# A change to a kernel

A Trainium2 kernel in raw Bass. Each change is traced through the code before it is run; then its result is given, and at the end why.

## The inputs

From the reference program:

~~~python
kernel_name = 'mk_prb_d2_jaxref_r8_58c9eb'
~~~

The reference program's inputs, by name, type and shape:

~~~text
L0_attn_hidden_states: float32 [2, 1024, 128]
L0_attn_q_w: float32 [768, 128]
L0_attn_k_w: float32 [768, 128]
L0_attn_v_w: float32 [192, 128]
L0_attn_a_w: float32 [6, 128]
L0_attn_b_w: float32 [6, 128]
L0_attn_g_w: float32 [192, 128]
L0_attn_o_w: float32 [128, 192]
L0_attn_conv_q_w: float32 [768, 4]
L0_attn_conv_k_w: float32 [768, 4]
L0_attn_conv_v_w: float32 [192, 4]
L0_attn_A_log: float32 [6]
L0_attn_dt_bias: float32 [6]
L0_attn_norm_weight: float32 [192]
L0_ffn_Wqkv: float32 [6, 128, 3072]
L0_ffn_q_scale: float32 [6, 64]
L0_ffn_k_scale: float32 [6, 64]
L0_ffn_Wo: float32 [6, 1024, 128]
L0_ffn_ln_g: float32 [6, 128]
L0_ffn_ln_b: float32 [6, 128]
L0_ffn_W1: float32 [6, 128, 682]
L0_ffn_b1: float32 [6, 682]
L0_ffn_W2: float32 [6, 341, 128]
L0_ffn_b2: float32 [6, 128]
L1_attn_Wq: float32 [128, 128]
L1_attn_bq: float32 [128]
L1_attn_Wk: float32 [128, 128]
L1_attn_bk: float32 [128]
L1_attn_Wv: float32 [128, 128]
L1_attn_bv: float32 [128]
L1_attn_Wo: float32 [128, 128]
L1_attn_bo: float32 [128]
L1_ffn_col_emb: float32 [16, 128]
L1_ffn_gate_w1: float32 [128, 64]
L1_ffn_gate_b1: float32 [64]
L1_ffn_gate_w2: float32 [64, 16]
L1_ffn_gate_b2: float32 [16]
L1_ffn_W_cols: float32 [16, 128, 32]
L1_ffn_b_cols: float32 [16, 32]
L1_ffn_proj_w: float32 [512, 128]
L1_ffn_proj_b: float32 [128]
L1_ffn_ln_g: float32 [128]
L1_ffn_ln_b: float32 [128]
~~~

## The kernel

This version passes the check below. Parts that the changes do not touch are left out, as marked.

~~~python
from contextlib import ExitStack
import numpy as np
import concourse.bass as bass
from concourse import mybir
F32 = mybir.dt.float32
BF16 = mybir.dt.bfloat16
I32 = mybir.dt.int32
ALU = mybir.AluOpType
ACT = mybir.ActivationFunctionType
AX = mybir.AxisListType.X
P = 128
BATCH, SEQ, D = 2, 1024, 128
# ... lines 13 to 18 left out
    def sb(name, shape, dt=F32):
        return ctx.enter_context(nc.sbuf_tensor(name, shape, dt))
# ... lines 21 to 32 left out
def rsqrt(eng, y, x, tmp, low, shift, done, n, tick):
    def step(ins, k):
        ins.then_inc(done, 1)
        eng.wait_ge(done, n + k)
        eng.sem_inc(tick, 1)
    step(eng.tensor_scalar(x, x, shift, low, ALU.add, ALU.max), 1)
    step(eng.tensor_scalar(y.bitcast(I32), x.bitcast(I32), -0.5, float(0x5F3759DF), ALU.mult, ALU.add), 2)
    step(eng.tensor_scalar(x, x, -0.5, None, ALU.mult), 3)
    for i in range(3):
# ... lines 42 to 44 left out
        last = eng.tensor_tensor(y, tmp, y, ALU.mult)
        if i < 2:
            step(last, 4 * i + 7)
    last.then_inc(done, 1)
def normalise(nc, x, xn, xnT, ident, tag):
    GT = 4
    with ExitStack() as ctx:
        sb, ps, sem = buffers(nc, ctx)
        st = sb(tag + "_st", [P, NT, 6])
        mv = sb(tag + "_mv", [P, NT, 2])
# ... lines 55 to 61 left out
        def _(dve):
# ... lines 63 to 65 left out
            for t in range(NT):
                dve.bn_aggr(mv[:, t, :], st[:, t, :]).then_inc(mv_rdy, 1)
            dve.wait_ge(mv_rdy, NT)
            for g in range(NT // GT):
                s = slice(GT * g, GT * g + GT)
                dve.tensor_tensor(xn[:, s, :], x[:, s, :], mv[:, s, 0:1].to_broadcast([P, GT, D]), ALU.subtract).then_inc(centred, 1)
            dve.wait_ge(rs_rdy, RSQRT_STEPS)
            for g in range(NT // GT):
                s = slice(GT * g, GT * g + GT)
                dve.wait_ge(centred, g + 1)
                dve.tensor_tensor(xn[:, s, :], xn[:, s, :],
                                  rstd[:, s].rearrange("p (t o) -> p t o", o=1).to_broadcast([P, GT, D]), ALU.mult).then_inc(xn_rdy, 1)
        @block.gpsimd
        def _(pool):
            pool.wait_ge(mv_rdy, NT)
            rsqrt(pool, rstd[:], mv[:, :, 1], tmp[:], 0.0, 1e-5, rs_rdy, 0, tick)
        @block.tensor
        def _(pe):
            for g in range(NT // GT):
# ... lines 85 to 87 left out
                for k in range(GT):
                    mm = pe.transpose(tp[g % 2][:, k, :], xn[:, GT * g + k, :], ident[:])
# ... lines 90 to 96 left out
def gated_delta(nc, x, xn, ident, identb, dram):
    with ExitStack() as ctx:
        sb, ps, sem = buffers(nc, ctx)
# ... lines 100 to 108 left out
        with ExitStack() as first:
# ... lines 110 to 116 left out
            normalise(nc, x, xn, lambda t, n: xnT[:, t // TB, KCONV - 1 + P * (t % TB):KCONV - 1 + P * (t % TB + n)], ident, "n0")
# ... lines 118 to 120 left out
GH, HK, HV, KCONV = 6, 128, 32, 4
KD, VD = GH * HK, GH * HV
# ... lines 123 to 128 left out
def delta_inputs(nc, ident, xnT, qT, kT, vT, gate, beta, rinv, decay, dram):
    beta, logdecay = beta
    with ExitStack() as ctx:
        sb, ps, sem = buffers(nc, ctx)
# ... lines 133 to 235 left out
        def _(act):
            act.wait_ge(init, 1)
            with act.Fori(0, BATCH) as b:
# ... lines 239 to 260 left out
                for c in range(2):
                    last = act.activation(ssqT[:, bass.ds(b, 1), 512 * c:512 * c + 512].rearrange("p a t -> p (a t)"),
                                          norms[c][0:2 * GH, :], ACT.Copy)
                last.then_inc(norm_rdy, 1)
# ... lines 265 to 278 left out
        def _(dve):
# ... lines 280 to 282 left out
            for i in range(2):
                last = dve.memset(raw[i][:, 0:KCONV - 1], 0.0)
            last.then_inc(init, 1)
# ... lines 286 to 308 left out
            def step(ins):
                nonlocal steps
                steps += 1
                ins.then_inc(gate_step, 1)
                dve.wait_ge(gate_step, steps)
            def over(row):
                return row[:].rearrange("p (o h) -> p o h", o=1).to_broadcast([P, NT, GH])
# ... lines 316 to 336 left out
        def _(pool):
# ... lines 338 to 341 left out
            pool.tensor_scalar(rinv[:, 0:GH, :], rinv[:, 0:GH, :], float(HK) ** -0.5, None, ALU.mult).then_inc(rinv_rdy, 1)
            pool.wait_ge(rinv_rdy, 1)
def delta_chunks(nc, spare, ident, identb, qT, kT, vT, gate, beta, logdecay, rinv, decay, dram):
    with ExitStack() as ctx:
        sb, ps, sem = buffers(nc, ctx)
# ... lines 347 to 405 left out
        def _(pe):
            pe.wait_ge(const_ld, 48)
            pe.wait_ge(init, 1)
            with pe.Fori(0, TB) as i:
# ... lines 410 to 426 left out
                for b in two:
                    pe.wait_ge(kT_rdy[b], i * 2 + 1)
                    pe.wait_ge(m1_rdy[b], i + 1)
                    for h0, hn in ((0, 4), (4, 2)):
                        pe.matmul(heads(g0[b])[:, h0:h0 + hn, :], identb[:],
                                  causal[:].rearrange("p (o t) -> p o t", o=1).to_broadcast([P, hn, P]),
# ... lines 433 to 528 left out
        def _(dve):
            def across(small, n):
                return small.rearrange("p (h o) -> p h o", o=1).to_broadcast([P, GH, n])
# ... lines 532 to 539 left out
            with dve.Fori(0, TB) as i:
# ... lines 541 to 560 left out
                for b in two:
                    dve.wait_ge(mt_rdy[b], i + 1)
                    dve.wait_ge(atm_rdy[b], i * LEVELS + 1)
                    dve.tensor_tensor(invT[b][:], ident[:].rearrange("p (o t) -> p o t", o=1).to_broadcast([P, GH, P]),
                                      atm[0][b][:], ALU.subtract).then_inc(tt0_rdy[b], 1)
                for l in range(1, LV):
                    for b in two:
                        dve.wait_ge(w_done[b], i * LV + l)
                        changed = columns(inv[b][:], l, 0)
                        dve.tensor_tensor(changed, changed, blocked(half_heads(g1[b]), l), ALU.subtract).then_inc(t_rdy[b], 1)
                for b in two:
                    dve.wait_ge(w_done[b], i * LV + LV)
                    changed = invT[b][0:P // 2, :, P // 2:P]
                    dve.tensor_tensor(changed, changed, half_heads(g1[b])[0:P // 2], ALU.subtract).then_inc(ttf_rdy[b], 1)
                small = lambda x: x.rearrange("p a h -> p (a h)")
                for b in two:
# ... lines 577 to 583 left out
                    dve.tensor_tensor(rhs[b][:], bv[b], rhs[b][:], ALU.subtract).then_inc(rhs_step[b], 1)
# ... lines 585 to 606 left out
        def _(pool):
            def across(small):
                return small.rearrange("p a h -> p (a h)").rearrange("p (h o) -> p h o", o=1).to_broadcast([P, GH, P])
            def over(mask):
                return mask.rearrange("p (o t) -> p o t", o=1).to_broadcast([P, GH, P])
# ... lines 612 to 641 left out
def delta_outputs(nc, x, ident, og, dram):
    with ExitStack() as ctx:
        sb, ps, sem = buffers(nc, ctx)
        nw = sb("o_nw", [P, VD])
        wo = sb("o_wo", [P, len(VB), D])
        sq = [sb(f"o_sq{i}", [P, VD]) for i in range(2)]
# ... lines 648 to 662 left out
        def _(act):
            act.dma_start(x[:], dram["x"].rearrange("(t p) d -> p t d", p=P)).then_inc(x_ld, 16)
            for t in range(NT):
                if t >= 2:
                    act.wait_ge(ms_rdy, t - 1)
                act.activation(sq[t % 2][:], og[:, t, :], ACT.Square, scale=float(VD) ** -0.5, accum_out=ms[:, t:t + 1]).then_inc(ms_rdy, 1)
            for t in range(NT):
                act.wait_ge(tp_done, t + 1)
                for c, (c0, cn) in enumerate(VB):
                    last = act.activation(oT[t % 2][0:cn, c, :], tp[t % 2][0:cn, P * c:P * c + P], ACT.Copy)
                last.then_inc(oT_rdy, 1)
# ... lines 674 to 715 left out
def pack_delta_weights(q_w, k_w, v_w, a_w, b_w, g_w, o_w, conv_q_w, conv_k_w, conv_v_w):
# ... lines 717 to 722 left out
    return (w_qkv, w_abg, np.ascontiguousarray(conv.reshape(NBLK, P, KCONV).transpose(1, 0, 2)),
            np.ascontiguousarray(wo.reshape(len(VB), P, D).transpose(1, 0, 2)))
DEPTH, HEADS, DH, WIN = 6, 16, 64, 32
INNER = HEADS * DH
DFF = int(D * 4 * 2 / 3)
HP = HEADS // 2
NWIN = P // WIN
FB = [(0, 128), (128, 128), (256, DFF - 256)]
C_QKV, C_V, C_WO = 0, 2 * INNER, 3 * INNER
C_W1 = C_WO + HP * D
C_W2 = C_W1 + 2 * DFF
C_B1 = C_W2 + len(FB) * D
C_LN = C_B1 + 2 * len(FB)
C_B2 = C_LN + 2
NWC = C_B2 + 1
WPARTS = [(0, 1300), (1300, 2600), (2600, 3900), (3900, NWC)]
TILES = DEPTH * NT
GT = 4
GROUPS = TILES // GT
FIRST_SLOT, LAST_SLOT = -3, TILES + 5
RN = 2 * HEADS + GT
NEWTON = 11
def group_at(n, offset):
    k, r = divmod(n - 5 - offset, GT)
    return k if r == 0 and 0 <= k < GROUPS else None
def vw_loads(m):
    return 8 if m % TB else 6
VW_TOTAL = [sum(vw_loads(i) for i in range(m + 1)) * 16 for m in range(TILES)]
def local_layers(nc, x, h0, ident, identb, dram):
    with ExitStack() as ctx:
        sb, ps, sem = buffers(nc, ctx)
        H = sb("l_H", [P, BATCH, SEQ + 1])
        wts = [sb(f"l_wts{i}", [P, NWC]) for i in range(2)]
        scales = [sb(f"l_scales{i}", [P, 4, DH]) for i in range(2)]
        tab = [sb(f"l_tab{i}", [P, 4, TB, DH]) for i in range(2)]
        maskb = sb("l_maskb", [P, 2, 2 * WIN], BF16)
        sq = sb("l_sq", [P, 2, 512])
# ... lines 760 to 765 stand in the diff
        qT = [sb(f"l_qT{i}", [P, HP, P]) for i in range(2)]
        kT = sb("l_kT", [P, HP, WIN + 2 * P])
        vn = [sb(f"l_vn{i}", [P, 2, 512]) for i in range(2)]
        vw = [sb(f"l_vw{i}", [P, NWIN, 512]) for i in range(2)]
        mx = sb("l_mx", [P, HEADS])
        rs = sb("l_rs", [P, HEADS])
        sd = [sb(f"l_sd{i}", [P, HEADS, 2 * WIN]) for i in range(2)]
        pn = sb("l_pn", [P, HP, 2, 2 * WIN])
        pT = sb("l_pT", [P, HP, P])
        oT = sb("l_oT", [P, HP, P])
        xt = sb("l_xt", [P, GT, D])
        st = sb("l_st", [P, GT, 6])
        mv = sb("l_mv", [P, GT, 2])
        xn = sb("l_xn", [P, GT, D])
        xnT = sb("l_xnT", [P, 512])
        gl = sb("l_gl", [P, 3, 512])
        u = sb("l_u", [P, 3, 512])
        edge = sb("l_edge", [P, 1])
        last_h = sb("l_last_h", [P, 512])
        A = [ps(f"l_A{i}", [P, 512]) for i in range(2)]
        S = ps("l_S", [P, HEADS, 2 * WIN])
        T = [ps(f"l_T{i}", [P, 512]) for i in range(2)]
        O = [ps(f"l_O{i}", [P, 512]) for i in range(2)]
        const_ld = sem("l_const_ld")
        w_ld = [sem(f"l_w_ld{i}") for i in range(2)]
        tab_ld = [sem(f"l_tab_ld{i}") for i in range(2)]
        init = sem("l_init")
        h0_done, h0_rdy = sem("l_h0_done"), sem("l_h0_rdy")
        tab_rdy = sem("l_tab_rdy")
        pq_done, sq_rdy, ss_rdy, rope_rdy, rot_rdy = (sem("l_" + s) for s in ("pq_done", "sq_rdy", "ss_rdy", "rope_rdy", "rot_rdy"))
        rn_step, rn_rdy, qk_rdy, qkT_done, qkT_rdy, kc_rdy = (sem("l_" + s) for s in (
            "rn_step", "rn_rdy", "qk_rdy", "qkT_done", "qkT_rdy", "kc_rdy"))
        s_done, mx_rdy, sd_rdy, e_rdy, rs_sum, rs_rdy, p_rdy = (sem("l_" + s) for s in (
            "s_done", "mx_rdy", "sd_rdy", "e_rdy", "rs_sum", "rs_rdy", "p_rdy"))
        v_done, v_rdy, vw_rdy = (sem("l_" + s) for s in ("v_done", "v_rdy", "vw_rdy"))
        pT_done, pT_rdy, pv_done, oT_rdy, y_done, h_rdy = (sem("l_" + s) for s in (
# ... lines 802 to 821 left out
        def _(sp):
# ... lines 823 to 825 left out
            def tables(layer):
                sp.dma_start(tab[layer % 2][:], dram["l_tables"]).then_inc(tab_ld[layer % 2], 16)
                sp.dma_start(scales[layer % 2][:].rearrange("p a d -> p (a d)"),
                             dram["l_scales"][layer:layer + 1].broadcast_to([P, 4 * DH])).then_inc(tab_ld[layer % 2], 16)
            def spread_values(m):
# ... lines 831 to 836 left out
                for e in range(2):
                    r = DH * e
                    if m % TB:
                        sp.dma_start(vw[p][r:r + WIN, 0, :], vn[1 - p][P - WIN:P, e, :]).then_inc(vw_rdy, 16)
                    sp.dma_start(vw[p][r + WIN:r + DH, 0, :], vn[p][0:WIN, e, :]).then_inc(vw_rdy, 16)
                    sp.dma_start(vw[p][r:r + DH, 2, :], vn[p][WIN:WIN + DH, e, :]).then_inc(vw_rdy, 16)
                    if e == 0:
                        sp.dma_start(vw[p][r:r + DH, 3, :], vn[p][DH:P, e, :]).then_inc(vw_rdy, 16)
                    else:
                        sp.dma_start(vw[p][r:r + DH, 1, :], vn[p][0:DH, e, :]).then_inc(vw_rdy, 16)
# ... lines 847 to 855 left out
            for n in range(FIRST_SLOT, LAST_SLOT + 1):
                layer, t = n // NT + 1, n % NT
                if n >= NT and t == 0 and layer < DEPTH:
                    sp.wait_ge(rope_rdy, 4 * n)
                    tables(layer)
                if n >= NT and 6 <= t < 10 and layer < DEPTH:
# ... lines 862 to 866 left out
        def _(pe):
            def project(m, j):
# ... lines 869 to 877 left out
                if i >= 2:
                    pe.wait_ge(sq_rdy, i - 1)
                    pe.wait_ge(rope_rdy, i - 1)
                pe.matmul(A[j % 2][:], cols(m), w_of(m)[:, C_QKV + 512 * j:C_QKV + 512 * j + 512],
                          start=True, stop=True).then_inc(pq_done, 1)
            def project_v(m):
                for e in range(2):
# ... lines 885 to 888 left out
                    pe.matmul(O[e][:], cols(m), w_of(m)[:, C_V + 512 * e:C_V + 512 * e + 512],
                              start=True, stop=True).then_inc(v_done, 1)
            def masks(m):
                pe.wait_ge(sd_rdy, m)
                for e in range(2):
                    pe.matmul(S[:, HP * e:HP * e + HP, :], identb[:],
                              maskb[:, (1 if m % TB == 0 else 0):(2 if m % TB == 0 else 1), :].to_broadcast([P, HP, 2 * WIN]),
                              start=True, stop=False, skip_group_check=True)
            def scores(m, pairs):
# ... lines 898 to 902 left out
                for pair in pairs:
                    for wd in range(NWIN):
                        for e in range(2):
                            r = slice(DH * e, DH * e + DH)
                            last = pe.matmul(S[WIN * wd:WIN * wd + WIN, HP * e + pair, :],
                                             qT[p][r, pair, WIN * wd:WIN * wd + WIN],
                                             kT[r, pair, P * p + WIN * wd:P * p + WIN * wd + 2 * WIN],
                                             start=False, stop=True, skip_group_check=True)
                if pairs[-1] == HP - 1:
                    last.then_inc(s_done, 1)
            def turn_probs(m, half):
                if half == 0:
                    pe.wait_ge(p_rdy, m + 1)
                    if m >= 1:
                        pe.wait_ge(h_rdy, m)
                elif m + 1 < TILES:
                    pe.wait_ge(qkT_rdy, 4 * (m + 1) + 4)
                for i in range(4):
                    last = pe.transpose(T[half][:, P * i:P * i + P], pn[:, 4 * half + i, :, :].rearrange("p e k -> p (e k)"), ident[:])
                last.then_inc(pT_done, 1)
            def values(m):
                p, n = m % 2, m + 1
                pe.wait_ge(pT_rdy, 2 * m + 2)
                pe.wait_ge(vw_rdy, VW_TOTAL[m])
                pe.wait_ge(v_rdy, 2 * min(n, TILES - 1) + 2)
                if n == TILES:
                    pe.wait_ge(oT_rdy, 2 * m)
                if group_at(n, 1) is not None:
                    pe.wait_ge(x_rdy, group_at(n, 1) + 1)
                if group_at(n, 2) is not None:
                    pe.wait_ge(xnT_rdy, group_at(n, 2) + 1)
                if group_at(n, 3) is not None:
                    pe.wait_ge(gl_rdy, 3 * group_at(n, 3) + 3)
                    pe.wait_ge(u_rdy, 3 * group_at(n, 3) + 1)
                if group_at(n, 4) is not None:
# ... lines 938 to 954 stand in the diff
            def turn_qk(m, c):
                pe.wait_ge(qk_rdy, 4 * m + c + 1)
                if c < 2:
                    if m >= 2:
                        pe.wait_ge(pT_rdy, 2 * (m - 2) + c + 1)
                    elif m == 1:
                        pe.wait_ge(qkT_rdy, c + 3)
                else:
                    pe.wait_ge(qkT_rdy, 4 * m + c - 1)
                for i in range(4):
                    last = pe.transpose(T[c % 2][:, P * i:P * i + P], qk[:, c, P * i:P * i + P], ident[:])
                last.then_inc(qkT_done, 1)
            def output(m):
                pe.wait_ge(oT_rdy, 2 * m + 2)
                if m + 2 < TILES:
                    pe.wait_ge(qkT_rdy, 4 * (m + 2) + 3)
                else:
                    pe.wait_ge(pT_rdy, 2 * m + 1)
                for pair in range(HP):
                    last = pe.matmul(T[0][:, 0:P], w_of(m)[:, C_WO + D * pair:C_WO + D * pair + D], oT[:, pair, :],
                                     start=(pair == 0), stop=(pair == HP - 1))
                last.then_inc(y_done, 1)
            def bank_free(n, bank):
                if has(n + 1):
                    pe.wait_ge(v_rdy, 2 * (n + 1) + bank + 1)
                else:
                    pe.wait_ge(oT_rdy, 2 * min(n, TILES) - 1 + bank)
            def group_in(n, k):
                b, c = group_cols(k)
                pe.wait_ge(h_rdy, GT * k + GT)
                if group_at(n, 4) is not None:
                    pe.wait_ge(f_rdy, group_at(n, 4) + 1)
                bank_free(n, 0)
                for i in range(GT):
                    last = pe.transpose(O[0][:, P * i:P * i + P], H[:, b, c + P * i:c + P * i + P], ident[:])
                last.then_inc(x_done, 1)
            def turn_norm(n, k):
# ... lines 992 to 994 left out
                for i in range(GT):
                    last = pe.transpose(O[0][:, P * i:P * i + P], xn[:, i, :], ident[:])
                last.then_inc(xnT_done, 1)
            def gates(k, i):
                c0, cn = FB[i]
                c = C_W1 + DFF + c0
                pe.matmul(O[i % 2][0:cn, :], wts[(k // 4) % 2][:, c:c + cn], xnT[:], start=True, stop=True).then_inc(g_done, 1)
            def linears(k, i):
                c0, cn = FB[i]
                c = C_W1 + c0
                pe.matmul(O[(i + 1) % 2][0:cn, :], wts[(k // 4) % 2][:, c:c + cn], xnT[:], start=True, stop=True).then_inc(a_done, 1)
            def narrow(k):
                pe.wait_ge(u_rdy, 3 * k + 3)
                for f, (c0, cn) in enumerate(FB):
                    last = pe.matmul(O[0][:], wts[(k // 4) % 2][0:cn, C_W2 + D * f:C_W2 + D * f + D], u[0:cn, f, :],
                                     start=(f == 0), stop=(f == len(FB) - 1))
                last.then_inc(f_done, 1)
            def turn_back(n, k):
                pe.wait_ge(f_rdy, k + 1)
                bank_free(n, 1)
                for i in range(GT):
                    last = pe.transpose(O[1][:, P * i:P * i + P], last_h[:, P * i:P * i + P], ident[:])
                last.then_inc(back_done, 1)
            banks = (T[0], T[1], O[0], O[1])
            for g in range(4):
                for i in range(GT):
                    last = pe.transpose(banks[g][:, P * i:P * i + P], h0[:, GT * g + i, :], ident[:])
                last.then_inc(h0_done, 1)
            pe.wait_ge(h0_rdy, 9)
            pe.wait_ge(const_ld, 16)
            for n in range(FIRST_SLOT, LAST_SLOT + 1):
# ... lines 1026 to 1035 left out
                if has(n):
                    masks(n)
                    scores(n, range(0, HP // 2))
                if has(n + 2):
                    project(n + 2, 1)
                if has(n):
                    scores(n, range(HP // 2, HP))
# ... lines 1043 to 1081 left out
        def _(act):
            def square(m, j):
                i = 4 * m + j
                act.wait_ge(pq_done, i + 1)
                if i >= 2:
                    act.wait_ge(ss_rdy, i - 1)
                act.activation(sq[:, j % 2, :], A[j % 2][:], ACT.Square).then_inc(sq_rdy, 1)
            def keep_pT(m, half):
                act.wait_ge(pT_done, 2 * m + half + 1)
                if m >= 1:
                    act.wait_ge(pv_done, m)
                act.activation(pT[:, 4 * half:4 * half + 4, :].rearrange("p a q -> p (a q)"), T[half][:], ACT.Copy).then_inc(pT_rdy, 1)
# ... lines 1094 to 1096 left out
            def keep_oT(m):
# ... lines 1098 to 1100 left out
                for bank in range(2):
                    act.activation(oT[:, 4 * bank:4 * bank + 4, :].rearrange("p a q -> p (a q)"), O[bank][:], ACT.Copy).then_inc(oT_rdy, 1)
            def keep_qkT(m, c):
# ... lines 1104 to 1110 left out
                else:
                    if m >= 1:
                        act.wait_ge(s_done, m)
                    dst = kT[:, 4 * (c - 2):4 * (c - 2) + 4, WIN + P * p:WIN + P * p + P]
                act.activation(dst, src, ACT.Copy).then_inc(qkT_rdy, 1)
            def keep_v(m):
# ... lines 1117 to 1120 left out
                for e in range(2):
                    act.wait_ge(v_done, 2 * m + e + 1)
                    act.activation(vn[m % 2][:, e, :], O[e][:], ACT.Copy).then_inc(v_rdy, 1)
            def keep_x(k):
                act.wait_ge(x_done, k + 1)
                act.wait_ge(xn_rdy, k)
                act.activation(xt[:].rearrange("p a d -> p (a d)"), O[0][:], ACT.Copy).then_inc(x_rdy, 1)
            def keep_norm(k):
# ... lines 1129 to 1131 left out
                act.activation(xnT[:], O[0][:], ACT.Identity, scale=w[:, C_LN:C_LN + 1], bias=w[:, C_LN + 1:C_LN + 2]).then_inc(xnT_rdy, 1)
            def gelu(k, i):
# ... lines 1134 to 1136 left out
                act.activation(gl[0:cn, i, :], O[i % 2][0:cn, :], ACT.Gelu,
                               bias=wts[(k // 4) % 2][0:cn, C_B1 + i:C_B1 + i + 1]).then_inc(gl_rdy, 1)
            banks = (T[0], T[1], O[0], O[1])
            act.wait_ge(w_ld[0], w_need(0))
            act.wait_ge(w_ld[1], w_need(1))
            for g in range(4):
                b, c = group_cols(g)
                act.wait_ge(h0_done, g + 1)
                act.activation(H[0:DH, b, c:c + 512], banks[g][0:DH, :], ACT.Copy).then_inc(h0_rdy, 1)
# ... lines 1146 to 1152 left out
                    gelu(group_at(n, 3), 2)
                if has(n + 2):
                    square(n + 2, 1)
                if has(n - 1):
                    keep_pT(n - 1, 0)
                if has(n + 2):
                    square(n + 2, 2)
                if has(n - 1):
                    keep_pT(n - 1, 1)
                if has(n):
                    exps(n)
                if has(n - 1):
                    keep_oT(n - 1)
                if has(n + 1):
                    keep_qkT(n + 1, 0)
                    keep_qkT(n + 1, 1)
                if has(n + 2):
                    square(n + 2, 3)
                if has(n + 1):
                    keep_qkT(n + 1, 2)
                    keep_qkT(n + 1, 3)
                    keep_v(n + 1)
                if group_at(n, 0) is not None:
                    keep_x(group_at(n, 0))
                if group_at(n, 2) is not None:
                    for i in range(2):
                        gelu(group_at(n, 2), i)
                if has(n + 3):
                    square(n + 3, 0)
        @block.vector
        def _(dve):
            def rope(m, j):
                i, p, t = 4 * m + j, m % 2, m % TB
                table = tab[(m // NT) % 2]
                src = A[j % 2][:]
# ... lines 1188 to 1198 stand in the diff
                                  table[:, a, t:t + 1, :].to_broadcast([P, 8, DH]), ALU.mult)
                if m >= 1:
                    dve.wait_ge(rot_rdy, 4 * (m - 1) + j + 1)
                swapped = src.rearrange("p (a e d) -> p a e d", a=8, e=2)[:, :, ::-1, :]
# ... lines 1203 to 1208 stand in the diff
                dve.wait_ge(mx_rdy, m + 1)
                if m >= 2:
                    dve.wait_ge(p_rdy, m - 1)
                dve.tensor_tensor(sd[m % 2][:], S[:], mx[:].rearrange("p (a o) -> p a o", o=1).to_broadcast([P, HEADS, 2 * WIN]),
                                  ALU.subtract).then_inc(sd_rdy, 1)
            def sums(m):
                dve.wait_ge(e_rdy, m + 1)
                if m >= 1:
                    dve.wait_ge(p_rdy, m)
                dve.tensor_reduce(rs[:], sd[m % 2][:], AX, ALU.add).then_inc(rs_sum, 1)
                dve.wait_ge(rs_sum, m + 1)
                dve.reciprocal(rs[:], rs[:]).then_inc(rs_rdy, 1)
            def inverse_roots(m):
                low, y, t, base = ss[m % 2][:], rn[m % 2][:], rn_t[:], NEWTON * m
                def step(ins, k):
                    ins.then_inc(rn_step, 1)
                    dve.wait_ge(rn_step, base + k)
# ... lines 1226 to 1234 stand in the diff
                    step(dve.scalar_tensor_tensor(y, t, 1.5, y, ALU.add, ALU.mult), 3 * i + 5)
                dve.sem_inc(rn_rdy, 1)
            def add_back(m):
                b, c = (m % NT) // TB, P * (m % TB)
                dve.wait_ge(y_done, m + 1)
                dve.tensor_tensor(H[0:DH, b, c:c + P], T[0][0:DH, 0:P], H[0:DH, b, c:c + P], ALU.add)
                dve.tensor_tensor(H[DH:P, b, c + 1:c + 1 + P], T[0][DH:P, 0:P], H[DH:P, b, c + 1:c + 1 + P], ALU.add).then_inc(h_rdy, 1)
            def moments(n, k):
                m = n + 2
                dve.wait_ge(x_rdy, k + 1)
                for i in range(GT):
                    dve.bn_stats(st[:, i, :], xt[:, i, :]).then_inc(st_rdy, 1)
                dve.wait_ge(st_rdy, GT * k + GT)
                for i in range(GT):
                    dve.bn_aggr(mv[:, i, :], st[:, i, :]).then_inc(mv_rdy, 1)
                dve.wait_ge(mv_rdy, GT * k + GT)
                dve.tensor_scalar(ss[m % 2][:, 2 * HEADS:], mv[:, :, 1], 1e-5, None, ALU.add).then_inc(var_rdy, 1)
            def edge_back(k):
                if k % 2 == 1 and k < GROUPS - 4:
                    b, c = group_cols(k)
                    dve.wait_ge(x_done, k + 1)
                    dve.wait_ge(edge_rdy, k // 2 + 1)
                    dve.tensor_copy(H[DH:P, b, c:c + 1], edge[DH:P, :]).then_inc(side_rdy, 1)
            def lone_roots(k):
                low, y, t, base = ss[0][:, 2 * HEADS:], rn[0][:, 2 * HEADS:], rn_t[:, 2 * HEADS:], NEWTON * TILES + NEWTON * (k - GROUPS + 2)
                def step(ins, j):
                    ins.then_inc(rn_step, 1)
                    dve.wait_ge(rn_step, base + j)
                step(dve.tensor_scalar(low, low, -0.5, None, ALU.mult), 1)
                step(dve.tensor_scalar(y.bitcast(I32), low.bitcast(I32), -0.5, float(0x5F3759DF - (1 << 30) - (1 << 22)),
                                       ALU.mult, ALU.add), 2)
                for i in range(3):
                    step(dve.tensor_tensor(t, y, y, ALU.mult), 3 * i + 3)
                    step(dve.tensor_tensor(t, t, low, ALU.mult), 3 * i + 4)
                    step(dve.scalar_tensor_tensor(y, t, 1.5, y, ALU.add, ALU.mult), 3 * i + 5)
            def normed(n, k):
# ... lines 1271 to 1277 stand in the diff
                dve.wait_ge(a_done, 3 * k + i + 1)
                dve.wait_ge(gl_rdy, 3 * k + i + 1)
                dve.wait_ge(f_done, k)
                dve.scalar_tensor_tensor(u[0:cn, i, :], O[(i + 1) % 2][0:cn, :], wts[(k // 4) % 2][0:cn, C_B1 + 3 + i:C_B1 + 4 + i],
                                         gl[0:cn, i, :], ALU.add, ALU.mult).then_inc(u_rdy, 1)
            def feed_back(k):
                b, c = group_cols(k)
                b2 = wts[(k // 4) % 2][:, C_B2:C_B2 + 1]
                up, low = slice(0, DH), slice(DH, P)
                dve.wait_ge(f_done, k + 1)
                if k >= GROUPS - 4:
                    dve.wait_ge(back_done, k - (GROUPS - 4))
                    dve.scalar_tensor_tensor(last_h[up, :], O[0][up, :], b2[up], H[up, b, c:c + 512], ALU.add, ALU.add)
                    dve.scalar_tensor_tensor(last_h[low, :], O[0][low, :], b2[low], H[low, b, c + 1:c + 513], ALU.add,
                                             ALU.add).then_inc(f_rdy, 1)
                elif k % 2 == 0:
                    dve.wait_ge(side_rdy, k // 2)
                    dve.scalar_tensor_tensor(edge[low, :], O[0][low, 511:512], b2[low], H[low, b, c + 512:c + 513], ALU.add,
                                             ALU.add).then_inc(edge_rdy, 1)
                    dve.scalar_tensor_tensor(H[up, b, c:c + 512], O[0][up, :], b2[up], H[up, b, c:c + 512], ALU.add, ALU.add)
                    dve.scalar_tensor_tensor(H[low, b, c + 1:c + 512], O[0][low, 0:511], b2[low], H[low, b, c + 1:c + 512],
                                             ALU.add, ALU.add).then_inc(f_rdy, 1)
                else:
                    dve.scalar_tensor_tensor(H[up, b, c:c + 512], O[0][up, :], b2[up], H[up, b, c:c + 512], ALU.add, ALU.add)
                    dve.scalar_tensor_tensor(H[low, b, c + 1:c + 513], O[0][low, :], b2[low], H[low, b, c + 1:c + 513],
                                             ALU.add, ALU.add).then_inc(f_rdy, 1)
            def result(k):
                g = k % 4
                part = x[:, GT * g:GT * g + GT, :].rearrange("p a d -> p (a d)")
                dve.wait_ge(back_done, k - (GROUPS - 4) + 1)
# ... lines 1308 to 1313 stand in the diff
                last = dve.memset(H[DH:P, b, 0:1], 0.0)
            last.then_inc(h0_rdy, 1)
            dve.wait_ge(init, 1)
            dve.sem_inc(init, 1)
            banks = (T[0], T[1], O[0], O[1])
            for g in range(4):
                b, c = group_cols(g)
                dve.wait_ge(h0_done, g + 1)
                dve.tensor_copy(H[DH:P, b, c + 1:c + 513], banks[g][DH:P, :]).then_inc(h0_rdy, 1)
            for n in range(FIRST_SLOT, LAST_SLOT + 1):
                if has(n + 2):
                    rope(n + 2, 0)
                if group_at(n, 1) is not None:
                    edge_back(group_at(n, 1))
                    moments(n, group_at(n, 1))
                if group_at(n, 3) is not None:
                    product(group_at(n, 3), 0)
                if group_at(n, 4) is not None:
                    feed_back(group_at(n, 4))
                if has(n):
                    soft_shift(n)
                if has(n + 2):
                    rope(n + 2, 1)
                    rope(n + 2, 2)
                if has(n):
                    sums(n)
                if has(n + 2):
                    rope(n + 2, 3)
                    if group_at(n, 1) is not None:
                        dve.wait_ge(var_rdy, group_at(n, 1) + 1)
                    inverse_roots(n + 2)
                elif group_at(n, 1) is not None:
                    dve.wait_ge(var_rdy, group_at(n, 1) + 1)
                    lone_roots(group_at(n, 1))
                if has(n - 1):
# ... lines 1349 to 1358 left out
        def _(pool):
# ... lines 1360 to 1362 left out
            def scale(m):
                p = m % 2
                pool.wait_ge(rn_rdy, m + 1)
                for j in range(4):
# ... lines 1367 to 1369 left out
                    pool.tensor_tensor(qk[:, j, :].rearrange("p (a d) -> p a d", d=DH),
                                       rot_a[p][:, j, :].rearrange("p (a d) -> p a d", d=DH),
                                       rn[p][:, 8 * j:8 * j + 8].rearrange("p (a o) -> p a o", o=1).to_broadcast([P, 8, DH]),
                                       ALU.mult).then_inc(qk_rdy, 1)
            def keys_before(m):
                if m >= 2:
                    pool.wait_ge(s_done, m - 1)
                if m % TB == 0:
                    pool.memset(kT[:, :, 0:WIN], 0.0).then_inc(kc_rdy, 1)
                else:
                    pool.wait_ge(qkT_rdy, 4 * m)
                    pool.tensor_copy(kT[:, :, 0:WIN], kT[:, :, 2 * P:2 * P + WIN]).then_inc(kc_rdy, 1)
            def probs(m):
# ... lines 1383 to 1385 left out
                pool.tensor_tensor(pn[:].rearrange("p a e k -> p e a k"), sd[m % 2][:].rearrange("p (e a) k -> p e a k", e=2),
                                   rs[:].rearrange("p (e a o) -> p e a o", e=2, o=1).to_broadcast([P, 2, HP, 2 * WIN]),
                                   ALU.mult).then_inc(p_rdy, 1)
            def table(layer, a):
                pool.wait_ge(tab_ld[layer % 2], 32 * (layer // 2 + 1))
                pool.tensor_tensor(tab[layer % 2][:, a, :, :], tab[layer % 2][:, a, :, :],
                                   scales[layer % 2][:, a:a + 1, :].to_broadcast([P, TB, DH]), ALU.mult).then_inc(tab_rdy, 1)
            for layer in range(2):
                for a in range(4):
                    table(layer, a)
            for n in range(FIRST_SLOT, LAST_SLOT + 1):
                if has(n + 1):
                    scale(n + 1)
                    if (n + 1) % 2 == 0:
                        keys_before(n + 1)
                if has(n + 2):
                    for j in range(3):
                        add_turned(n + 2, j)
                if has(n):
                    probs(n)
                if has(n + 2):
                    add_turned(n + 2, 3)
                layer, t = n // NT + 1, n % NT
                if n >= NT and 2 <= t < 6 and layer < DEPTH:
                    table(layer, t - 2)
def local_layer_constants():
    half = np.arange(0, DH, 2, dtype=np.float32)
    inv_freq = (np.float32(1.0) / np.float32(10000.0) ** (half / np.float32(DH))).astype(np.float32)
    pos = np.arange(SEQ, dtype=np.float32)
    freqs = np.concatenate([pos[:, None] * inv_freq[None, :]] * 2, -1)
    base = (half + np.float32(0.4 * DH)) / np.float32(1.4 * DH)
    power = (pos - SEQ // 2) / np.float32(WIN // 2)
    scale = np.concatenate([base[None, :] ** power[:, None]] * 2, -1).astype(np.float32)
    cos, sin = np.cos(freqs), np.sin(freqs)
    sign = np.where(np.arange(DH) < DH // 2, -1, 1).astype(np.float32)
    tabs = np.stack([cos * scale * 8.0, sin * sign * scale * 8.0, cos / scale, sin * sign / scale])
    tables = tabs.reshape(4, TB, P, DH).transpose(2, 0, 1, 3).astype(np.float32)
    i, j = np.arange(P)[:, None, None] % WIN, np.arange(2 * WIN)[None, None, :]
    out = (j < i) | (j > i + WIN)
    first = (np.arange(2)[None, :, None] == 1) & (np.arange(P)[:, None, None] < WIN) & (j < WIN)
    mask = np.where(out | first, np.float32(NEG), np.float32(0))
    return np.ascontiguousarray(tables), np.ascontiguousarray(mask)
def pack_local_weights(Wqkv, q_scale, k_scale, Wo, ln_g, ln_b, W1, b1, W2, b2):
# ... lines 1429 to 1434 stand in the diff
        wts[:, 0:cn, C_W2 + D * f:C_W2 + D * f + D] = W2[:, c0:c0 + cn]
        wts[:, 0:cn, C_B1 + f] = b1[:, DFF + c0:DFF + c0 + cn]
        wts[:, 0:cn, C_B1 + 3 + f] = b1[:, c0:c0 + cn]
    wts[:, :, C_LN], wts[:, :, C_LN + 1], wts[:, :, C_B2] = ln_g, ln_b, b2
    swap = lambda s: np.concatenate([s[:, DH // 2:], s[:, :DH // 2]], 1)
    scales = np.concatenate([q_scale, swap(q_scale), k_scale, swap(k_scale)], 1)
    return wts, np.ascontiguousarray(scales)
AH, AD = 16, D // 16
SPAN = 3 * P
APR = AH // 2
VW = 32
QUADS = AH * VW // P
def windowed_attention(nc, x, xnT, ident, identb, dram):
    with ExitStack() as ctx:
        sb, ps, sem = buffers(nc, ctx)
        w = sb("a_w", [P, 3, D])
        wo = sb("a_wo", [P, QUADS, D])
        bias = sb("a_bias", [P, 2])
        bias_q = sb("a_bias_q", [P, 1])
        row_b = sb("a_row_b", [1, 2, D])
        ones_row = sb("a_ones_row", [1, P])
        heads = sb("a_heads", [P, AH])
        spread = sb("a_spread", [P, P])
        maskb = sb("a_mask", [P, NT, 2, P], BF16)
        qT = sb("a_qT", [P, NT * P])
        kT = sb("a_kT", [P, P + NT * P + P])
        v = sb("a_v", [P, NT + 2, AH, AD])
        vwin = [sb(f"a_vwin{i}", [P, 3, AH, VW]) for i in range(2)]
        qz = sb("a_qz", [P, AH, P])
        negmax = sb("a_negmax", [P, APR, 2])
        pr = [sb(f"a_pr{i}", [P, 2, SPAN]) for i in range(2)]
        pT = [sb(f"a_pT{i}", [P, 2, SPAN]) for i in range(4)]
        oT = sb("a_oT", [P, QUADS * P])
        inv = sb("a_inv", [P, QUADS * P])
        s_ps = [ps(f"a_s{i}", [P, 2, 512]) for i in range(2)]
# ... lines 1470 to 1483 left out
        def by_tile(eng, tile, last):
# ... lines 1485 to 1489 left out
            last(NT - 1)
# ... lines 1491 to 1495 left out
        def _(pe):
# ... lines 1497 to 1526 left out
            def turn(t, p):
# ... lines 1528 to 1557 left out
            def tile(t, par, first):
                for p in range(APR + 2):
                    if p < APR:
                        scores(t, p)
                    if 1 <= p <= APR:
                        turn(t, p - 1)
# ... lines 1564 to 1569 left out
            def last(t):
                spread_sums(t)
                project_out(t)
            by_tile(pe, tile, last)
        @block.scalar
        def _(act):
            act.wait_ge(bq_rdy, 1)
            for a in range(2):
                for c in range(NC):
# ... lines 1579 to 1581 left out
                    act.activation(dst, s_ps[n % 2][:, 0, :], ACT.Identity, bias=bias_q[:] if a == 0 else bias[:, 1:2],
                                   scale=float(AD) ** -0.5 if a == 0 else 1.0).then_inc(proj_rdy, 1)
# ... lines 1584 to 1616 left out
        def _(dve):
# ... lines 1618 to 1628 left out
            dve.tensor_scalar(bias_q[:], bias[:, 0:1], float(AD) ** -0.5, None, ALU.mult).then_inc(bq_rdy, 1)
            def maxima(t, p):
                q = t * APR + p
                dve.wait_ge(s_done, q + 1)
                dve.tensor_reduce(negmax[:, p, :], s_ps[p % 2][:, :, 0:SPAN], AX, ALU.max, negate=True).then_inc(mx_rdy, 1)
# ... lines 1634 to 1643 left out
            def add(t):
                dve.wait_ge(y_done, t + 1)
                xt = x[:, bass.ds(t, 1), :].rearrange("q a d -> q (a d)")
                dve.tensor_tensor(xt, xt, y_ps[:, 0:D], ALU.add).then_inc(x_rdy, 1)
# ... lines 1648 to 1657 left out
            def last(t):
# ... lines 1659 to 1662 left out
            by_tile(dve, tile, last)
        @block.gpsimd
        def _(pool):
            pool.wait_ge(w_ld, LOADED)
            pool.wait_ge(proj_rdy, 2 * NC)
            def tile(t, par, first):
                for h in range(AH):
# ... lines 1670 to 1672 left out
                    pool.tensor_tensor(qz[:, h, :], qT[:, bass.ds(t * P, P)], heads[:, h:h + 1].to_broadcast([P, P]),
                                       ALU.mult).then_inc(qz_rdy, 1)
            by_tile(pool, tile, lambda t: None)
def pack_attention_weights(Wq, Wk, Wv, Wo):
    wo = np.zeros((4, VW, QUADS, D), np.float32)
    wo[:, 0:AD] = Wo.reshape(QUADS, 4, AD, D).transpose(1, 2, 0, 3)
    return np.ascontiguousarray(np.stack([Wq, Wk, Wv], 1)), wo.reshape(P, QUADS, D)
def attention_constants():
    i, j = np.arange(P)[:, None], np.arange(P)[None, :]
    before, behind = j < i, j > i
# ... lines 1683 to 1691 left out
def column_mixture(nc, x, xn, xnT, ident, dram):
    with ExitStack() as ctx:
        sb, ps, sem = buffers(nc, ctx)
# ... lines 1695 to 1717 left out
        mv = sb("m_mv", [P, NT, 2])
# ... lines 1719 to 1735 left out
        def over(small, n):
            return small.rearrange("p (t o) -> p t o", o=1).to_broadcast([P, NT, n])
# ... lines 1738 to 1814 left out
        def _(dve):
            dve.memset(ones_row[:], 1.0).then_inc(init, 1)
            dve.tensor_tensor(xsq[:], xn[:], xn[:], ALU.mult).then_inc(xss_rdy, 1)
# ... lines 1818 to 1820 left out
            dve.tensor_reduce(ess[:], esq[:], AX, ALU.add).then_inc(ess_rdy, 1)
            dve.wait_ge(xss_rdy, 1)
            dve.tensor_reduce(xss[:], xsq[:], AX, ALU.add).then_inc(xss_rdy, 1)
# ... lines 1824 to 1840 left out
            link(dve.tensor_reduce(best[:], lg[:], AX, ALU.max))
            link(dve.tensor_tensor(ex[:], lg[:], over(best[:], NCOL), ALU.subtract))
            assert steps == MIX_EX
            link(dve.tensor_tensor(ca[:], lg[:], over(best[:], NCOL), ALU.is_equal))
            link(dve.tensor_tensor(ca[:], ca[:], order[:].rearrange("p (o c) -> p o c", o=1).to_broadcast([P, NT, NCOL]), ALU.mult))
            link(dve.tensor_reduce(top[:], ca[:], AX, ALU.max))
            link(dve.tensor_tensor(ca[:], ca[:], over(top[:], NCOL), ALU.is_equal))
            dve.wait_ge(act_step, 2)
            link(dve.tensor_reduce(tot[:], ex[:], AX, ALU.add))
# ... lines 1850 to 1859 left out
            for g in range(NG):
                s = slice(4 * g, 4 * g + 4)
                dve.wait_ge(y_done, g + 1)
                dve.tensor_tensor(y[:, s, :], yp[g % 2][:].rearrange("p (t d) -> p t d", d=D), xn[:, s, :], ALU.add).then_inc(y_rdy, 1)
# ... lines 1864 to 1867 left out
            for t in range(NT):
                dve.bn_aggr(mv[:, t, :], st[:, t, :]).then_inc(mv_rdy, 1)
            dve.wait_ge(mv_rdy, NT)
            dve.tensor_tensor(y[:], y[:], mv[:, :, 0:1].to_broadcast([P, NT, D]), ALU.subtract).then_inc(out_step, 1)
# ... lines 1872 to 1875 left out
            dve.tensor_tensor(y[:], y[:], lng[:, 0:1, :].to_broadcast([P, NT, D]), ALU.mult).then_inc(out_step, 1)
            dve.tensor_tensor(x[:], x[:], lng[:, 1:2, :].to_broadcast([P, NT, D]), ALU.add).then_inc(out_step, 1)
# ... lines 1878 to 1881 left out
        def _(pool):
# ... lines 1883 to 1889 left out
            rsqrt(pool, rstd[:], mv[:, :, 1], rtm[:], 0.0, 1e-5, rs_step, 0, ptick)
def pack_mixture_weights(W_cols, b_cols, gate_b1, gate_b2, proj_w, proj_b, ln_g, ln_b):
    w = np.ascontiguousarray(W_cols.transpose(1, 0, 2).reshape(D, NCOL * NNEU))
    pw = np.ascontiguousarray(proj_w.reshape(CB, P, D).transpose(1, 0, 2))
    bcol = np.zeros((P, CB + 1), np.float32)
    bcol[:, 0:CB] = b_cols.reshape(CB, P).T
# ... lines 1896 to 1900 left out
def program(nc, dram):
    with ExitStack() as ctx:
        sb, ps, sem = buffers(nc, ctx)
        x = sb("x", [P, NT, D])
        xn = sb("xn", [P, NT, D])
# ... lines 1906 to 1915 left out
        gated_delta(nc, x, xn, ident, identb, dram)
        local_layers(nc, x, xn, ident, identb, dram)
        with ExitStack() as second:
            xnT = second.enter_context(nc.sbuf_tensor("xnT2", [P, NT * P], F32))
            normalise(nc, x, xn, lambda t, n: xnT[:, P * t:P * (t + n)], ident, "n1")
            windowed_attention(nc, x, xnT, ident, identb, dram)
            column_mixture(nc, x, xn, xnT, ident, dram)
# ... lines 1923 to 1927 left out
def kernel(L0_attn_hidden_states, L0_attn_q_w, L0_attn_k_w, L0_attn_v_w, L0_attn_a_w, L0_attn_b_w, L0_attn_g_w, L0_attn_o_w,
# ... lines 1929 to 1951 left out
    arrays = {"x": A(L0_attn_hidden_states).reshape(-1, D), "ident": np.eye(P, dtype=np.float32), "identb": np.eye(P, dtype=bf16),
# ... lines 1953 to 1965 left out
    return r.results[0]["result"].reshape(BATCH, SEQ, D)
~~~

## The check

Each version is built for the chip and then run in the instruction-level simulator with its race detector on. The run must end, and the outputs must be finite and agree with the reference within bounds. A version can fail by a data race, a semaphore race, a deadlock, NaN or inf, wrong values, a read of memory that it has not written, or a refusal by the build. The simulator fills memory that was never written with NaN and refuses most reads of bytes that still belong to an earlier tile. The race detector takes semaphore waits and drains, with what follows from them, as order. Queue order serves between TensorE's matmuls and transposes, except in the row-tile case below; on another engine it does not order a compute instruction's write after an earlier compute instruction's read, whatever the distance. It also counts as data races, when nothing orders them, two engines on one PSUM bank and 32-partition quadrant, reads included; two matmuls from different row tiles of one tiling mode into one bank and quadrant; and two Pool instructions in which different Q7 cores both read or both write the same 16 partitions, the cores being counted from each operand's start partition. A wait on an engine's compute instruction covers its earlier compute instructions. Most reads of SBUF or PSUM bytes last written under another tensor's name are refused, padding included.

## Change 1, to the kernel above

~~~diff
--- before.py
+++ after.py
@@ -760,6 +760,8 @@
         ss = [sb(f"l_ss{i}", [P, RN]) for i in range(2)]
         rn = [sb(f"l_rn{i}", [P, RN]) for i in range(2)]
         rn_t = sb("l_rn_t", [P, RN])
+        half = sb("l_half", [P, RN])
+        magic = sb("l_magic", [P, RN])
         rot_a = [sb(f"l_rot_a{i}", [P, 4, 512]) for i in range(2)]
         rot_b = sb("l_rot_b", [P, 4, 512])
         qk = sb("l_qk", [P, 4, 512])
@@ -938,17 +940,17 @@
                     pe.wait_ge(f_rdy, group_at(n, 4) + 1)
                 if group_at(n, 5) is not None and group_at(n, 5) >= GROUPS - 4:
                     pe.wait_ge(back_rdy, group_at(n, 5) - (GROUPS - 4) + 1)
-                for turn in range(2):
-                    for i in range(4):
-                        for wd in range(NWIN):
-                            for bank in range(2):
-                                e, pair = bank ^ turn, 4 * bank + i
+                for i in range(4):
+                    for wd in range(NWIN):
+                        for bank in range(2):
+                            for e in range(2):
+                                pair, half = 4 * bank + i, e ^ bank
                                 r = slice(DH * e, DH * e + DH)
                                 if (wd, e) == (1, 0) or (wd, e) == (3, 1):
                                     keys = vn[p][r, e, DH * pair:DH * pair + DH]
                                 else:
                                     keys = vw[p][r, wd, DH * pair:DH * pair + DH]
-                                last = pe.matmul(O[bank][r, P * i + WIN * wd:P * i + WIN * wd + WIN], keys,
+                                last = pe.matmul(O[bank][DH * half:DH * half + DH, P * i + WIN * wd:P * i + WIN * wd + WIN], keys,
                                                  pT[r, pair, WIN * wd:WIN * wd + WIN], start=True, stop=True,
                                                  skip_group_check=True)
                 last.then_inc(pv_done, 1)
@@ -1188,11 +1190,7 @@
                 a = 2 * (j // 2)
                 if j == 0 and m % NT == 0:
                     dve.wait_ge(tab_rdy, 4 * (m // NT) + 4)
-                dve.wait_ge(sq_rdy, i + 1)
-                if j == 0 and m >= 2:
-                    dve.wait_ge(rn_rdy, m - 1)
-                dve.tensor_reduce(ss[p][:, 8 * j:8 * j + 8], sq[:, j % 2, :].rearrange("p (a d) -> p a d", d=DH),
-                                  AX, ALU.add).then_inc(ss_rdy, 1)
+                dve.wait_ge(pq_done, i + 1)
                 if m >= 2:
                     dve.wait_ge(qk_rdy, 4 * (m - 2) + j + 1)
                 dve.tensor_tensor(rot_a[p][:, j, :].rearrange("p (a d) -> p a d", d=DH), src.rearrange("p (a d) -> p a d", d=DH),
@@ -1203,6 +1201,11 @@
                 sins = table[:, a + 1, t:t + 1, :].rearrange("p a (e d) -> p a e d", e=2)
                 dve.tensor_tensor(rot_b[:, j, :].rearrange("p (a e d) -> p a e d", a=8, e=2), swapped,
                                   sins.to_broadcast([P, 8, 2, DH // 2]), ALU.mult).then_inc(rope_rdy, 1)
+                dve.wait_ge(sq_rdy, i + 1)
+                if j == 0 and m >= 2:
+                    dve.wait_ge(rn_rdy, m - 1)
+                dve.tensor_reduce(ss[p][:, 8 * j:8 * j + 8], sq[:, j % 2, :].rearrange("p (a d) -> p a d", d=DH),
+                                  AX, ALU.add).then_inc(ss_rdy, 1)
             def soft_shift(m):
                 dve.wait_ge(s_done, m + 1)
                 dve.tensor_reduce(mx[:], S[:], AX, ALU.max).then_inc(mx_rdy, 1)
@@ -1226,9 +1229,8 @@
                 if m >= 2:
                     dve.wait_ge(qk_rdy, 4 * (m - 2) + 4)
                 dve.wait_ge(ss_rdy, 4 * m + 4)
-                step(dve.tensor_scalar(low, low, 1e-24, -0.5, ALU.max, ALU.mult), 1)
-                step(dve.tensor_scalar(y.bitcast(I32), low.bitcast(I32), -0.5, float(0x5F3759DF - (1 << 30) - (1 << 22)),
-                                       ALU.mult, ALU.add), 2)
+                step(dve.scalar_tensor_tensor(low, low, 1e-24, half[:], ALU.max, ALU.mult), 1)
+                step(dve.scalar_tensor_tensor(y.bitcast(I32), low.bitcast(I32), -0.5, magic[:], ALU.mult, ALU.add), 2)
                 for i in range(3):
                     step(dve.tensor_tensor(t, y, y, ALU.mult), 3 * i + 3)
                     step(dve.tensor_tensor(t, t, low, ALU.mult), 3 * i + 4)
@@ -1271,7 +1273,8 @@
                 r = rn[n % 2][:, 2 * HEADS:]
                 dve.wait_ge(xnT_done, k)
                 for i in range(GT):
-                    last = dve.tensor_scalar(xn[:, i, :], xt[:, i, :], mv[:, i, 0:1], r[:, i:i + 1], ALU.subtract, ALU.mult)
+                    last = dve.scalar_tensor_tensor(xn[:, i, :], xt[:, i, :], mv[:, i, 0:1], r[:, i:i + 1].to_broadcast([P, D]),
+                                                    ALU.subtract, ALU.mult)
                 last.then_inc(xn_rdy, 1)
             def product(k, i):
                 cn = FB[i][1]
@@ -1308,6 +1311,8 @@
                 dve.tensor_tensor(part, O[1][:], part, ALU.add).then_inc(back_rdy, 1)
             for p in range(2):
                 dve.memset(ss[p][:], 1.0)
+            dve.memset(half[:], -0.5)
+            dve.memset(magic[:], float(0x5F3759DF - (1 << 30) - (1 << 22)))
             dve.memset(vw[0][:], 0.0)
             dve.memset(vw[1][:], 0.0).then_inc(init, 1)
             for b in range(BATCH):
@@ -1429,6 +1434,8 @@
     wts = np.zeros((DEPTH, P, NWC), np.float32)
     wts[:, :, C_QKV:C_V] = Wqkv[:, :, 0:2 * INNER]
     wts[:, :, C_V:C_WO] = Wqkv[:, :, 2 * INNER:].reshape(DEPTH, P, HP, 2, DH).transpose(0, 1, 3, 2, 4).reshape(DEPTH, P, INNER)
+    Wo = Wo.reshape(DEPTH, HP, 2, DH, D).copy()
+    Wo[:, HP // 2:] = Wo[:, HP // 2:, ::-1]
     wts[:, :, C_WO:C_W1] = Wo.reshape(DEPTH, HP, P, D).transpose(0, 2, 1, 3).reshape(DEPTH, P, HP * D)
     wts[:, :, C_W1:C_W2] = W1
     for f, (c0, cn) in enumerate(FB):
~~~

### Trace

**Step 1: the diff in order.**
- Hunk 1 adds SBUF tensors `half` and `magic`, [P, 36] fp32, 288 bytes per partition together.
- Hunk 2 reorders the loops in `values`. The output half becomes `e ^ bank` in `O[bank]`; `pT` and `vw`/`vn` are still read at `r`.
- Hunk 3, in `rope`: the wait on `sq_rdy` and the `ss` reduce leave the front, and a wait on `pq_done` takes their place.
- Hunk 4 puts that wait, the `rn_rdy` wait and the reduce after the `rot_b` multiply.
- Hunk 5, `inverse_roots`: two `tensor_scalar` become `scalar_tensor_tensor` with `half` and `magic`.
- Hunk 6, `normed`: the second scalar becomes a broadcast tensor of `rn`.
- Hunk 7 fills `half` and `magic` on the Vector engine.
- Hunk 8, host side: the two heads of each pair from 4 upward swap rows in `Wo`.

**Step 2: names and space.** Does `half` collide with another name? In `values` it is a local of that function, and in `turn_probs` and `keep_pT` a parameter. `inverse_roots` assigns no `half`, so it takes the SBUF tensor on the printed lines. The growth is small, so no sum is needed.

**Step 3: PE row tiles in `values`.** Do two row tiles write one bank and quadrant? At i=0, wd=0:
- bank 0, e=0: row tile 0, partitions 0-63 of `O[0]`.
- bank 0, e=1: row tile 64, partitions 64-127 of `O[0]`.
- bank 1, e=0: half=1, row tile 0, partitions 64-127 of `O[1]`.
- bank 1, e=1: half=0, row tile 64, partitions 0-63 of `O[1]`.

The relation is e = half ^ bank for each i and wd, up to i=3, wd=3. Each (bank, half) therefore has exactly one row tile. The Trainium skill's tensor engine page takes the row position from the operands' start and the column position from the output's start, so (0, 64) and (64, 0) are legal placements. Each matmul has `start=True, stop=True`, and columns P*i+32*wd are disjoint, so no partial sum is lost when bits are cleared. The waits on `v_rdy` and the group semaphores cover both whole banks as before.

**Step 4: the values that follow from the swap.** `keep_oT` copies `O[bank][:]` into `oT[:, 4*bank:4*bank+4]`. For pair 5, rows 0-63 hold e=1 and rows 64-127 hold e=0. `output` multiplies by the pair's rows of `Wo`. The host views `Wo` as (DEPTH, 8, 2, 64, 128), and `Wo[:, 4:] = Wo[:, 4:, ::-1]` exchanges precisely those rows; NumPy handles the overlapping assignment. Pairs 0-3 stay. The contraction is the same sum, so the two halves of this edit agree.

**Step 5: `rope` without the early `sq_rdy` wait.** What keeps the Vector read of A apart from the Scalar read? The Scalar side:
- `act.wait_ge(pq_done, i + 1)`
- for i >= 2, `act.wait_ge(ss_rdy, i - 1)`
- `act.activation(sq[:, j % 2, :], A[j % 2][:], ACT.Square).then_inc(sq_rdy, 1)`

The Vector side now:
- `dve.wait_ge(pq_done, i + 1)`
- for m >= 2, a `qk_rdy` wait at 4*(m-2)+j+1
- `dve.tensor_tensor(rot_a..., src...)` with `src = A[j % 2][:]`

First trip, m=0, j=0, i=0: the matmul into `A[0]` raises `pq_done` to 1. `square(0, 0)` needs `pq_done` >= 1, and the first multiply of `rope(0, 0)` needs `pq_done` >= 1 and the tables. Both read all 128 partitions of `A[0]`, a full 2 KiB bank. Neither waits for the other before reading.

**Step 6: can another chain order them?** The table wait, `tab_rdy` >= 4, comes from Pool work on loaded tables, and its printed lines have no wait on a square. For m=0, j=1, i=1, even that wait is absent: `square(0, 1)` and `rope(0, 1)` on `A[1]` both start from `pq_done` >= 2. Middle trip m=10, j=2, i=42: the Scalar engine waits for `ss_rdy` >= 41, posted after `rope` 40, while the Vector engine waits for `qk_rdy` >= 35, which concerns m=8. Square 42 has no order with multiply 42. In the last tile, m=47, j=3, i=191, the `qk_rdy` threshold is 184, belonging to m=45; the same gap remains. The second multiply waits on `rot_rdy` for m-1 only, which also says nothing of square i.

The removed `dve.wait_ge(sq_rdy, i + 1)` was the order, and its new place is after both reads of `src`. Both accesses being reads does not help: the Trainium skill's PSUM page says Scalar read with Vector read on one bank and quadrant collides, and the check counts reads too. This is a data race.

**Step 7: the moved reduce.** Does the later `ss_rdy` make a cycle? `project` i waits for `sq_rdy` and `rope_rdy` at i-1, both concerning transfer i-2. Square i waits for reduce i-2. Reduce i waits for square i, which does not need reduce i. The chain always points backwards, so it advances. The reduce of `sq` still follows its own `sq_rdy` wait, and `A` is not overwritten before both engines have passed i-2.

**Step 8: the root constants.** `half` and `magic` are memset before `dve.memset(vw[1][:], 0.0).then_inc(init, 1)` and `dve.wait_ge(init, 1)`; a wait on that instruction covers the earlier memsets. Arithmetic: max(low, 1e-24) * -0.5, then bits * -0.5 + magic, both as before. The Vector engine computes in fp32, so 519526879 rounds like the immediate. Shapes are [P, 36] throughout, and all operands are SBUF tensors starting at partition 0.

**Step 9: `normed`.** The first scalar is `mv[:, i, 0:1]`; `r[:, i:i+1]` broadcast to [P, 128] matches `xt[:, i, :]`. Subtract then multiply gives the same value. Waits printed before it are unchanged; those left out cannot be read.

**Step 10: weighing.** The head swap, the constants and the broadcast hold. Moving the `sq_rdy` wait behind the two multiplies lets Scalar and Vector reads of one A bank run unordered from the first tile of the local layers. The detector looks for missing order, not luck in timing, so this should be reported on every schedule. No deadlock or refused operand stands before it. The forecast is a data race on PSUM bank `A[0]` or `A[1]`.

Verdict before the run: it fails with a data race (chance of passing: 3 in 100).

### Result

The version failed with a data race.

~~~text
PsumBankConflict: PSUM bank conflict (core 0): Activation READ(l_A0) and the earlier DVE READ(l_A0) both use PSUM bank 0, partitions 0-31, and nothing orders them: the earlier instruction is DVE instruction #581 and engine Activation is only synchronized with DVE instructions through #579.
Prior Instruction I-27959 : DVE TensorTensor out=[dt.float32@l_rot_b_set:[[2048, 128], [1, 512]]] in=[dt.float32@l_A0_set+32:[[512, 128], [64, 8], [-32, 2], [1, 32]], dt.float32@l_tab0_set+512:[[2048, 128], [0, 8], [1, 64]]] op=AluOpType.mult  update:S[l_rope_rdy]++1
Current Instruction I-23555 : ACT Activation wait:S[l_pq_done]>=1 out=[dt.float32@l_sq_set:[[1024, 128], [1, 512]]] in=[dt.float32@l_A0_set:[[512, 128], [1, 512]], 0, 1, 0] func=ActivationFunctionType.Square  update:S[l_sq_rdy]++1
~~~

## Trying a fix

Steps 5 and 6 found this fault: DVE instruction #581 is the `rot_b` multiply reading `l_A0`, and the Activation Square waits only for `l_pq_done` >= 1. A repair must put the `sq_rdy` wait before both multiplies; the reduce may stay last.

~~~diff
--- before.py
+++ after.py
@@ -1191,5 +1191,5 @@
                 if j == 0 and m % NT == 0:
                     dve.wait_ge(tab_rdy, 4 * (m // NT) + 4)
-                dve.wait_ge(pq_done, i + 1)
+                dve.wait_ge(sq_rdy, i + 1)
                 if m >= 2:
                     dve.wait_ge(qk_rdy, 4 * (m - 2) + j + 1)
@@ -1202,5 +1202,4 @@
                 dve.tensor_tensor(rot_b[:, j, :].rearrange("p (a e d) -> p a e d", a=8, e=2), swapped,
                                   sins.to_broadcast([P, 8, 2, DH // 2]), ALU.mult).then_inc(rope_rdy, 1)
-                dve.wait_ge(sq_rdy, i + 1)
                 if j == 0 and m >= 2:
                     dve.wait_ge(rn_rdy, m - 1)
~~~

Square i now ends before either multiply reads the bank, and it follows `pq_done`, so the matmul is covered as well. Square i waits for reduce i-2; `project` i already needed the multiplies of i-2 through `rope_rdy`, so the later reduce adds no cycle. No count or space total moves. The remaining risk is a fault hidden behind this one in `values` or the mixed-dtype root constants; both looked sound. Chance of passing: 88 in 100.

The patched version passed the check.

The check reports nothing unordered and no second fault; the patched version was not run on a chip. The try says that a repair "must" put the `sq_rdy` wait before both multiplies, which is too strong: the rule asks only for an order between the two reads, and a Square that waits for `rope_rdy` of its own transfer would also give one. That form was not run. The patch cures the fault with one wait moved ahead of both multiplies. It gives up the change's overlap of the Scalar and Vector reads of one A bank, but keeps the reduce behind the multiplies. The other hunks passed only together; no run tested one alone.

## Why change 1 failed

The deciding rule is that two engines on one PSUM bank and 32-partition quadrant conflict, reads included. It comes from the check's text and the Trainium skill's PSUM page. In the passing kernel `dve.wait_ge(sq_rdy, i + 1)` stood before both reads in `rope`.

A chip would be harmed where the two reads overlap. The PSUM page measured the ScalarE-read with VectorE-read pairing as `PSUM_COLLISION`, with mostly wrong data in the colliding reads.

The trace in hindsight. The forecast was right. Steps 5 and 6 decided it: they set the shared `pq_done` threshold beside the displaced `sq_rdy` wait.

Step 6 is false where it says "In the last tile, m=47, j=3, i=191, the `qk_rdy` threshold is 184". With `BATCH * SEQ / P` = 16 tiles per layer and `DEPTH` = 6, `TILES` is 96. The last tile is m=95, with i=383 and threshold 4*93+4 = 376. The missing order is the same there.

Step 6 leans on printed Pool lines only, as it says, and step 9 leaves unseen waits open. The patched version keeps the head swap, the root constants and the `normed` broadcast, so its pass settles them together for the check.

To carry over. When a wait is moved or swapped for an earlier semaphore to start a PSUM read sooner, list every other engine that reads or writes the same bank and 32-partition quadrant, and for each access find the order, direct or through other waits, that keeps it apart from the moved read.
